# A change to a kernel

A Trainium2 kernel in Tile for eight cores. Each change is traced through the code before it is run; then its result is given, and at the end why.

## The inputs

From the reference program:

~~~python
kernel_name = 'mk_adj_preln_d1_adj_r2_3937d6'
_drawn_inputs = setup_float32
def setup_float32(seed: int=0):
    np.random.seed(seed)
    _w = jnp.asarray
    def _rec_inputs():
        import jax
        import jax.numpy as jnp
        _gk = jax.random.key(0)
        x = 7.22e-05 + 1 * jax.random.normal(jax.random.fold_in(_gk, 1), (8, 2048, 128), jnp.float32)
        _a = jax.random.bernoulli(jax.random.fold_in(_gk, 2), 0.000976562, (2048, 2048))
        _a = jnp.logical_or(_a, jnp.swapaxes(_a, -1, -2))
        _a = jnp.logical_or(_a, jnp.eye(2048, dtype=bool))
        _af = _a.astype(jnp.float32)
        _af = _af * jax.random.uniform(jax.random.fold_in(_gk, 3), (2048, 2048), jnp.float32, 0.05, 0.119748)
        adj = _af
        return (x, adj)
    x, adj = _rec_inputs()
    def _L0_gnn_setup():
        import jax, jax.numpy as jnp
        import numpy as np
        B, N, F_IN, F_OUT = (8, 2048, 128, 128)
        key = jax.random.key(0)
        k1, k2, k3 = jax.random.split(key, 3)
        H = jax.random.normal(k1, (B, N, F_IN), dtype=jnp.float32)
        W = jax.random.normal(k2, (F_IN, F_OUT), dtype=jnp.float32) * (1.0 / np.sqrt(F_IN))
        A = jax.random.normal(k3, (N, N), dtype=jnp.float32) * (1.414 * np.sqrt(2.0 / (N + N)))
        return {'H': H, 'W': W, 'A': A}
    _L0_gnn_all = _L0_gnn_setup()
    _L0_gnn_in = {k: v for k, v in _L0_gnn_all.items() if k in ('W',)}
    del _L0_gnn_all
    return {'x': x, 'adj': adj, 'L0_gnn_W': _L0_gnn_in['W']}
def setup_float32(seed=0):
    import zlib
    import numpy as np
    out = dict(_drawn_inputs(seed))
    spreads = {}
    factors = {}
    for name, (base, spread) in spreads.items():
        noise = np.random.default_rng([zlib.crc32(name.encode()), seed]).standard_normal(out[name].shape)
        drawn = base * np.exp(spread * noise) if base else spread * noise
        out[name] = jnp.asarray(drawn.astype(out[name].dtype))
    for name, factor in factors.items():
        out[name] = (out[name] * factor).astype(out[name].dtype)
    return out
def setup_inputs():
    return {k: jnp.asarray(v).astype(jnp.bfloat16) for k, v in setup_float32(0).items()}
~~~

## The kernel

This version passes the check below.

~~~python
from concourse import bass, mybir
from concourse.libnrt import ArmIdentity, get_dma_mask_from_physical
from concourse.masks import make_identity
F32 = mybir.dt.float32
BF = mybir.dt.bfloat16
ALU = mybir.AluOpType
ACT = mybir.ActivationFunctionType
AX = mybir.AxisListType
ET = mybir.EngineType
B, N, F = 8, 2048, 128
NR = 8
NB = N // NR
T = 16
EPS = 1e-5
N_ARMS = 512
WARM1 = 24
WARM2 = 6
TINY = 1e-37
def input_shard_spec():
    return {"x": (None, ("core_a", "core_b", "hbm"), None)}
def _chip_of(arm):
    base = arm.logical - arm.logical % 8
    first = arm.pa.phys - arm.pa.pnc
    chip = {}
    for k in range(N_ARMS):
        a = ArmIdentity(k, n=N_ARMS)
        if base <= a.logical < base + 8 and a.node_id_4 == arm.node_id_4:
            chip[a.logical - base] = a.pa
    assert len(chip) == 8 and all(p.rid == arm.pa.rid for p in chip.values())
    return chip
def _plan():
    plan = {}
    for k in range(N_ARMS):
        arm = ArmIdentity(k, n=N_ARMS)
        chip = _chip_of(arm)
        masks = {r: get_dma_mask_from_physical(chip[r].phys, chip[0].phys) for r in range(1, NR)}
        plan[arm.logical, arm.node_id_4] = (arm.logical % 8, chip[0], masks)
    return plan
PLAN = _plan()
def kernel(tc, ins, outs):
    nc = tc.nc
    x, adj, W = ins["x"], ins["adj"], ins["L0_gnn_W"]
    out = outs[0]
    from contextlib import ExitStack
    with ExitStack() as st:
        pool = st.enter_context(tc.sbuf_pool(name="sb", bufs=1))
        psp = st.enter_context(tc.psum_pool(name="psp", bufs=8))
        zsp = st.enter_context(tc.sbuf_pool(name="zs", bufs=3))
        def bank():
            return psp.tile([128, 512], F32, name="bank")
        H = [pool.tile([128, T, F], BF, name=f"H{b}") for b in range(B)]
        G = [pool.tile([128, NR, 2 * F], BF, name=f"G{b}") for b in range(B)]
        O = [pool.tile([128, 2 * F], BF, name=f"O{b}") for b in range(B)]
        da = pool.tile([128, T], F32, name="da")
        tcc = st.enter_context(
            tc.collective(
                replica_groups=[list(range(8))],
                shared_outs=[h[:] for h in H] + [g[:] for g in G] + [da[:]],
                sems=20,
            )
        )
        sem_d, sem_lh, sem_lo = tcc.sems[17:20]
        xs = pool.tile([128, B, 2, F], BF, name="xs")
        xf = xs[:].rearrange("p b j f -> p b (j f)")
        xv = x[:, :, :].rearrange("b (p j) f -> p b (j f)", j=2)
        for k in range(2):
            nc.scalar.dma_start(out=xf[:, 2 * k : 2 * k + 2, :], in_=xv[:, 2 * k : 2 * k + 2, :])
        p_sp = nc.sync.partition_id()
        p_dve = nc.vector.partition_id()
        acol = pool.tile([128, T, NB], BF, name="acol")
        arow = [pool.tile([128, N], BF, name=f"arow{i}") for i in range(2)]
        acol_src = adj[:, bass.ds(p_sp * NB, NB)].rearrange("(p t) n -> p t n", t=T)
        for i in range(2):
            nc.sync.dma_start(out=arow[i][:], in_=adj[bass.ds(p_sp * NB + 128 * i, 128), :])
        CUTS = (0, 4, 8, 12, 14, 16)
        for lo, hi in zip(CUTS, CUTS[1:]):
            nc.sync.dma_start(out=acol[:, lo:hi, :], in_=acol_src[:, lo:hi, :])
        nc.sync.dma_start(out=xf[:, 4:8, :], in_=xv[:, 4:8, :])
        w = pool.tile([F, F], BF, name="w")
        nc.sync.dma_start(out=w[:], in_=W[:, :])
        st.enter_context(tc.manual_schedule(engines={ET.DVE, ET.PE, ET.Activation, ET.Pool}))
        ident = pool.tile([128, 128], BF, name="ident")
        make_identity(nc, ident[:])
        ones = pool.tile([128, 128], BF, name="ones")
        nc.vector.memset(ones[:], 1.0)
        junk = pool.tile([128, 256], BF, name="junk")
        nc.vector.memset(junk[:], 0.0)
        def warm(n):
            ps = bank()
            for _ in range(n):
                nc.tensor.matmul(ps[:, 0:NB], ones[:], junk[:], start=True, stop=True)
        epst = pool.tile([128, 1], F32, name="epst")
        nc.vector.memset(epst[:], EPS)
        tiny = pool.tile([128, 1], F32, name="tiny")
        nc.vector.memset(tiny[:], TINY)
        dummy = pool.tile([128, 1], F32, name="dummy")
        nc.scalar.activation(out=dummy[:], in_=epst[:], func=ACT.Sqrt)
        mask = pool.tile([128, 16], F32, name="mask")
        nc.vector.tensor_copy(out=mask[:], in_=ident[:, bass.ds(p_dve * 16, 16)])
        warm(WARM1)
        stt = pool.tile([128, 2 * B, 6], F32, name="stats")
        small = {n: pool.tile([128, 2 * B], F32, name=n) for n in ("ms", "df", "v2", "rs", "nmr")}
        hp = pool.tile([128, B, 2, F], BF, name="hp")
        yn = pool.tile([128, B, 2, F], BF, name="yn")
        def stats(b):
            for j in range(2):
                nc.vector.bn_stats(out=stt[:, 2 * b + j, :], in_=xs[:, b, j, :])
        def moments(b0, b1):
            sl = slice(2 * b0, 2 * b1)
            ms, df, v2, rs, nmr = (small[n][:, sl] for n in ("ms", "df", "v2", "rs", "nmr"))
            q = stt[:, sl, :]
            nc.vector.tensor_tensor(out=df, in0=q[:, :, 1], in1=q[:, :, 4], op=ALU.subtract)
            nc.vector.tensor_tensor(out=v2, in0=q[:, :, 2], in1=q[:, :, 5], op=ALU.add)
            nc.vector.scalar_tensor_tensor(out=df, in0=df, scalar=0.25, in1=df, op0=ALU.mult, op1=ALU.mult)
            nc.vector.tensor_tensor(out=ms, in0=q[:, :, 1], in1=q[:, :, 4], op=ALU.add)
            nc.vector.scalar_tensor_tensor(out=v2, in0=v2, scalar=1.0 / F, in1=df, op0=ALU.mult, op1=ALU.add)
            nc.scalar.activation(out=v2, in_=v2, func=ACT.Sqrt, bias=epst[:])
            nc.vector.reciprocal(out=rs, in_=v2)
            nc.vector.scalar_tensor_tensor(out=nmr, in0=ms, scalar=-0.5, in1=rs, op0=ALU.mult, op1=ALU.mult)
        def norm_act(b):
            for j in range(2):
                k = 2 * b + j
                nc.scalar.activation(
                    out=hp[:, b, j, :], in_=xs[:, b, j, :], func=ACT.Relu,
                    scale=small["rs"][:, k : k + 1], bias=small["nmr"][:, k : k + 1],
                )
        def norm_dve(b0, b1):
            for b in range(b0, b1):
                for j in range(2):
                    k = 2 * b + j
                    nc.vector.tensor_scalar(
                        out=yn[:, b, j, :], in0=xs[:, b, j, :], scalar1=small["rs"][:, k : k + 1],
                        scalar2=small["nmr"][:, k : k + 1], op0=ALU.mult, op1=ALU.add,
                    )
            nc.vector.tensor_scalar(
                out=hp[:, b0:b1, :, :], in0=yn[:, b0:b1, :, :], scalar1=0.0, scalar2=None, op0=ALU.max
            )
        for b in range(4):
            stats(b)
        moments(0, 4)
        norm_dve(0, 2)
        for b in range(2, 4):
            norm_act(b)
        def send_h(b):
            inc = tcc.remote_dma_broadcast_einops(
                H[b][:], hp[:, b, :, :], remote_sem=tcc.sems[b], local_sem=sem_lh,
                repeat="R (q e) j f -> S (R q) (e j) f", sizes={"e": 8, "j": 2},
            )
            tcc.wait_inc(tcc.sems[b], inc, acquire=[H[b][:]])
        send_h(0)
        def half(i):
            return slice(128 * i, 128 * i + 128)
        Sf = pool.tile([128, T * (NB + 1)], BF, name="S")
        S = Sf[:, 0 : T * NB].rearrange("p (t n) -> p t n", n=NB)
        Sdiag = Sf[:, :].rearrange("p (t m) -> p t m", m=NB + 1)[:, :, 0:NB:16]
        banks = [bank() for _ in range(T // 2)]
        def rows(i):
            art = arow[i][:].rearrange("p (m t) -> p m t", t=T)
            for t in range(T):
                c = NB * (t % 2) + 128 * i
                nc.tensor.matmul(
                    banks[t // 2][:, c : c + 128], art[:, :, t], ident[:], start=(i == 0 and t % 2 == 0), stop=False
                )
        def evac(ps, t0, t1, act):
            dst = S[:, t0:t1, :]
            psv = ps.rearrange("p (k n) -> p k n", n=NB)
            if act:
                nc.scalar.activation(out=dst, in_=psv, func=ACT.Relu, scale=0.5)
            else:
                nc.vector.tensor_scalar(out=dst, in0=psv, scalar1=0.5, scalar2=0.0, op0=ALU.mult, op1=ALU.max)
        def cols(c):
            nc.tensor.matmul(banks[c][:], ident[:], acol[:, 2 * c : 2 * c + 2, :], start=False, stop=True)
            if c < T // 2 - 1:
                evac(banks[c][:], 2 * c, 2 * c + 2, c % 2 == 0)
            else:
                for k in range(2):
                    evac(banks[c][:, NB * k : NB * k + NB], 2 * c + k, 2 * c + k + 1, k == 0)
        def degree(c):
            for t in range(2 * c, 2 * c + 2):
                nc.tensor.matmul(dps, ones[:], S[:, t, :], start=(t == 0), stop=(t == T - 1))
        rows(0)
        rows(1)
        dps = bank()[:, 0:NB]
        for c in range(4):
            cols(c)
        degree(0)
        degree(1)
        cols(4)
        cols(5)
        degree(2)
        cols(6)
        degree(3)
        cols(7)
        stats(4)
        stats(5)
        for c in range(4, 8):
            degree(c)
        drec = pool.tile([128, NB], F32, name="drec")
        dsq = pool.tile([128, NB], F32, name="dsq")
        nc.scalar.activation(out=dsq[:], in_=dps, func=ACT.Sqrt, bias=tiny[:])
        dinc = tcc.remote_dma_broadcast_einops(
            da[:], dsq[0:1, :], remote_sem=sem_d, local_sem=sem_lh,
            repeat="R p (q t) -> S (R q p) t", sizes={"t": T, "q": 16},
        )
        tcc.wait_inc(sem_d, dinc, acquire=[da[:]])
        for b in range(1, 4):
            send_h(b)
        warm(WARM2)
        dtm2 = pool.tile([128, T, 16], F32, name="dtm2")
        nc.vector.scalar_tensor_tensor(
            out=dtm2[:], in0=dps.rearrange("p (q t) -> p t q", t=T), scalar=TINY,
            in1=mask[:].unsqueeze(1).to_broadcast([128, T, 16]), op0=ALU.add, op1=ALU.mult,
        )
        nc.vector.tensor_tensor(out=Sdiag, in0=Sdiag, in1=dtm2[:], op=ALU.subtract)
        dl = pool.tile([128, T], F32, name="dl")
        nc.vector.reciprocal(out=dl[:], in_=da[:])
        L = [pool.tile([128, NB], BF, name=f"L{t}") for t in range(T)]
        for t in range(T):
            if t % 3 == 2:
                nc.scalar.activation(out=L[t][:], in_=S[:, t, :], func=ACT.Copy, scale=dl[:, t : t + 1])
            else:
                nc.vector.tensor_scalar(
                    out=L[t][:], in0=S[:, t, :], scalar1=dl[:, t : t + 1], scalar2=None, op0=ALU.mult
                )
        moments(4, 6)
        for b in range(4, 6):
            norm_act(b)
            send_h(b)
        nc.vector.reciprocal(out=drec[:], in_=dsq[:])
        def post(b, z, lo, hi, zs):
            cols_ = slice(2 * lo, 2 * hi)
            nc.vector.scalar_tensor_tensor(
                out=zs[:, cols_], in0=z[:, cols_], scalar=-1.0, in1=drec[:, cols_], op0=ALU.mult, op1=ALU.mult
            )
            y = bank()
            zsv = zs[:, 0 : 2 * hi].rearrange("f (p j) -> f p j", j=2)
            for j in range(2):
                nc.tensor.matmul(y[0:hi, j * F : j * F + F], zsv[:, :, j], w[:], start=True, stop=True)
            nc.vector.scalar_tensor_tensor(
                out=O[b][lo:hi, :], in0=y[lo:hi, 0 : 2 * F], scalar=0.0, in1=xf[lo:hi, b, :],
                op0=ALU.max, op1=ALU.add,
            )
        outv = out[:, :, :].rearrange("b (r p j) f -> b p r (j f)", r=NR, j=2)
        def gather(b, lo, hi, sem, last=False):
            for arm in tc.SwitchCoreId([ET.Pool, ET.SP], n=N_ARMS):
                rank, root, masks = PLAN[arm.logical, arm.node_id_4]
                if rank == 0:
                    nc.sync.dma_start(out=outv[b, lo:hi, 0, :], in_=O[b][lo:hi, :])
                    tcc.wait_inc(sem, sum(m.bit_count() for m in masks.values()), acquire=[G[b][lo:hi, :, :]])
                    nc.sync.dma_start(out=outv[b, lo:hi, 1:, :], in_=G[b][lo:hi, 1:, :])
                else:
                    tcc.remote_dma(
                        G[b][lo:hi, rank, :], O[b][lo:hi, :], remote_sem=sem, local_sem=sem_lo,
                        pid=root.pnc, routing_id=root.rid, dma_engine_mask=masks[rank],
                    )
                    if last:
                        tcc.wait_inc(
                            sem_lo, (B + 1) * masks[rank].bit_count(),
                            acquire_for_writing=[o[:] for o in O], block_collective=True,
                        )
        def zs_tile():
            return zsp.tile([128, NB], BF, name="zs")
        prev = None
        for b in range(B - 1):
            z = bank()
            for t in range(T):
                nc.tensor.matmul(z[:, 0:NB], H[b][:, t, :], L[t][:], start=(t == 0), stop=(t == T - 1))
                if t == 5 and prev is not None:
                    post(b - 1, prev, 0, 128, zs_tile())
                    if b == 1:
                        stats(6)
                        stats(7)
                        moments(6, 8)
                        norm_act(6)
                        norm_act(7)
            if b > 0:
                gather(b - 1, 0, 128, tcc.sems[B + b - 1])
                if b + 5 < B:
                    send_h(b + 5)
            prev = z
        b = B - 1
        zs = zs_tile()
        z = [bank(), bank()]
        for i in range(2):
            for t in range(T):
                nc.tensor.matmul(
                    z[i][:, half(i)], H[b][:, t, :], L[t][:, half(i)], start=(t == 0), stop=(t == T - 1)
                )
                if t == 9:
                    if i == 0:
                        post(b - 1, prev, 0, 128, zs_tile())
                    else:
                        post(b, z[0], 0, 64, zs)
            if i == 0:
                gather(b - 1, 0, 128, tcc.sems[B + b - 1])
        gather(b, 0, 64, tcc.sems[B + b])
        post(b, z[1], 64, 128, zs)
        tcc.wait_inc(
            sem_lh, 9 * nc.gpsimd.remote_dma_broadcast_local_sem_inc,
            acquire_for_writing=[hp[:], dsq[:]], block_collective=True,
        )
        gather(b, 64, 128, tcc.sems[B + b + 1], last=True)
~~~

## The check

Each version is built for the chip and then run in the instruction-level simulator with its race detector on. The run must end, and the outputs must be finite and agree with the reference within bounds. A version can fail by a data race, a semaphore race, a deadlock, NaN or inf, wrong values, a read of memory that it has not written, or a refusal by the build. The simulator fills memory that was never written with NaN and refuses most reads of bytes that still belong to an earlier tile. Tile gives a tile its slot at its first write; tiles of one tag take their slots in the order in which the code first writes them, while other ready work may be reordered; a deadlock over slots is found when the kernel is built.

## Change 1, to the kernel above

~~~diff
--- before.py
+++ after.py
@@ -105,18 +105,28 @@
         def stats(b):
             for j in range(2):
                 nc.vector.bn_stats(out=stt[:, 2 * b + j, :], in_=xs[:, b, j, :])
-        def moments(b0, b1):
+        def moments(b0, b1, eng):
             sl = slice(2 * b0, 2 * b1)
             ms, df, v2, rs, nmr = (small[n][:, sl] for n in ("ms", "df", "v2", "rs", "nmr"))
             q = stt[:, sl, :]
-            nc.vector.tensor_tensor(out=df, in0=q[:, :, 1], in1=q[:, :, 4], op=ALU.subtract)
-            nc.vector.tensor_tensor(out=v2, in0=q[:, :, 2], in1=q[:, :, 5], op=ALU.add)
-            nc.vector.scalar_tensor_tensor(out=df, in0=df, scalar=0.25, in1=df, op0=ALU.mult, op1=ALU.mult)
-            nc.vector.tensor_tensor(out=ms, in0=q[:, :, 1], in1=q[:, :, 4], op=ALU.add)
-            nc.vector.scalar_tensor_tensor(out=v2, in0=v2, scalar=1.0 / F, in1=df, op0=ALU.mult, op1=ALU.add)
+            eng.tensor_tensor(out=df, in0=q[:, :, 1], in1=q[:, :, 4], op=ALU.subtract)
+            eng.tensor_tensor(out=v2, in0=q[:, :, 2], in1=q[:, :, 5], op=ALU.add)
+            eng.scalar_tensor_tensor(out=df, in0=df, scalar=0.25, in1=df, op0=ALU.mult, op1=ALU.mult)
+            eng.tensor_tensor(out=ms, in0=q[:, :, 1], in1=q[:, :, 4], op=ALU.add)
+            eng.scalar_tensor_tensor(out=v2, in0=v2, scalar=1.0 / F, in1=df, op0=ALU.mult, op1=ALU.add)
             nc.scalar.activation(out=v2, in_=v2, func=ACT.Sqrt, bias=epst[:])
+            return ms, v2, rs, nmr
+        def finish(ms, v2, rs, nmr):
             nc.vector.reciprocal(out=rs, in_=v2)
             nc.vector.scalar_tensor_tensor(out=nmr, in0=ms, scalar=-0.5, in1=rs, op0=ALU.mult, op1=ALU.mult)
+        def norm_pool(b):
+            for j in range(2):
+                k = 2 * b + j
+                nc.gpsimd.tensor_scalar(
+                    out=yn[:, b, j, :], in0=xs[:, b, j, :], scalar1=small["rs"][:, k : k + 1],
+                    scalar2=small["nmr"][:, k : k + 1], op0=ALU.mult, op1=ALU.add,
+                )
+            nc.gpsimd.tensor_scalar(out=hp[:, b, :, :], in0=yn[:, b, :, :], scalar1=0.0, scalar2=None, op0=ALU.max)
         def norm_act(b):
             for j in range(2):
                 k = 2 * b + j
@@ -137,10 +147,9 @@
             )
         for b in range(4):
             stats(b)
-        moments(0, 4)
+        finish(*moments(0, 4, nc.vector))
         norm_dve(0, 2)
-        for b in range(2, 4):
-            norm_act(b)
+        norm_act(2)
         def send_h(b):
             inc = tcc.remote_dma_broadcast_einops(
                 H[b][:], hp[:, b, :, :], remote_sem=tcc.sems[b], local_sem=sem_lh,
@@ -148,15 +157,17 @@
             )
             tcc.wait_inc(tcc.sems[b], inc, acquire=[H[b][:]])
         send_h(0)
+        send_h(1)
+        norm_pool(3)
         def half(i):
             return slice(128 * i, 128 * i + 128)
         Sf = pool.tile([128, T * (NB + 1)], BF, name="S")
         S = Sf[:, 0 : T * NB].rearrange("p (t n) -> p t n", n=NB)
         Sdiag = Sf[:, :].rearrange("p (t m) -> p t m", m=NB + 1)[:, :, 0:NB:16]
         banks = [bank() for _ in range(T // 2)]
-        def rows(i):
+        def rows(i, lo, hi):
             art = arow[i][:].rearrange("p (m t) -> p m t", t=T)
-            for t in range(T):
+            for t in range(lo, hi):
                 c = NB * (t % 2) + 128 * i
                 nc.tensor.matmul(
                     banks[t // 2][:, c : c + 128], art[:, :, t], ident[:], start=(i == 0 and t % 2 == 0), stop=False
@@ -170,19 +181,18 @@
                 nc.vector.tensor_scalar(out=dst, in0=psv, scalar1=0.5, scalar2=0.0, op0=ALU.mult, op1=ALU.max)
         def cols(c):
             nc.tensor.matmul(banks[c][:], ident[:], acol[:, 2 * c : 2 * c + 2, :], start=False, stop=True)
-            if c < T // 2 - 1:
-                evac(banks[c][:], 2 * c, 2 * c + 2, c % 2 == 0)
-            else:
-                for k in range(2):
-                    evac(banks[c][:, NB * k : NB * k + NB], 2 * c + k, 2 * c + k + 1, k == 0)
+            evac(banks[c][:], 2 * c, 2 * c + 2, c % 2 == 0)
         def degree(c):
             for t in range(2 * c, 2 * c + 2):
                 nc.tensor.matmul(dps, ones[:], S[:, t, :], start=(t == 0), stop=(t == T - 1))
-        rows(0)
-        rows(1)
+        rows(0, 0, T)
+        rows(1, 0, 11)
         dps = bank()[:, 0:NB]
-        for c in range(4):
-            cols(c)
+        cols(0)
+        cols(1)
+        rows(1, 11, T)
+        cols(2)
+        cols(3)
         degree(0)
         degree(1)
         cols(4)
@@ -203,8 +213,9 @@
             repeat="R p (q t) -> S (R q p) t", sizes={"t": T, "q": 16},
         )
         tcc.wait_inc(sem_d, dinc, acquire=[da[:]])
-        for b in range(1, 4):
+        for b in range(2, 4):
             send_h(b)
+        late = moments(4, 6, nc.gpsimd)
         warm(WARM2)
         dtm2 = pool.tile([128, T, 16], F32, name="dtm2")
         nc.vector.scalar_tensor_tensor(
@@ -216,16 +227,18 @@
         nc.vector.reciprocal(out=dl[:], in_=da[:])
         L = [pool.tile([128, NB], BF, name=f"L{t}") for t in range(T)]
         for t in range(T):
+            if t == 6:
+                finish(*late)
+                norm_pool(5)
             if t % 3 == 2:
                 nc.scalar.activation(out=L[t][:], in_=S[:, t, :], func=ACT.Copy, scale=dl[:, t : t + 1])
             else:
                 nc.vector.tensor_scalar(
                     out=L[t][:], in0=S[:, t, :], scalar1=dl[:, t : t + 1], scalar2=None, op0=ALU.mult
                 )
-        moments(4, 6)
-        for b in range(4, 6):
-            norm_act(b)
-            send_h(b)
+        norm_act(4)
+        send_h(4)
+        send_h(5)
         nc.vector.reciprocal(out=drec[:], in_=dsq[:])
         def post(b, z, lo, hi, zs):
             cols_ = slice(2 * lo, 2 * hi)
@@ -240,12 +253,12 @@
                 out=O[b][lo:hi, :], in0=y[lo:hi, 0 : 2 * F], scalar=0.0, in1=xf[lo:hi, b, :],
                 op0=ALU.max, op1=ALU.add,
             )
+            nc.scalar.dma_start(out=outv[b, lo:hi, 0, :], in_=O[b][lo:hi, :])
         outv = out[:, :, :].rearrange("b (r p j) f -> b p r (j f)", r=NR, j=2)
         def gather(b, lo, hi, sem, last=False):
             for arm in tc.SwitchCoreId([ET.Pool, ET.SP], n=N_ARMS):
                 rank, root, masks = PLAN[arm.logical, arm.node_id_4]
                 if rank == 0:
-                    nc.sync.dma_start(out=outv[b, lo:hi, 0, :], in_=O[b][lo:hi, :])
                     tcc.wait_inc(sem, sum(m.bit_count() for m in masks.values()), acquire=[G[b][lo:hi, :, :]])
                     nc.sync.dma_start(out=outv[b, lo:hi, 1:, :], in_=G[b][lo:hi, 1:, :])
                 else:
@@ -265,14 +278,15 @@
             z = bank()
             for t in range(T):
                 nc.tensor.matmul(z[:, 0:NB], H[b][:, t, :], L[t][:], start=(t == 0), stop=(t == T - 1))
-                if t == 5 and prev is not None:
+                if t == (15 if b == 1 else 5) and prev is not None:
+                    if b == 2:
+                        norm_act(6)
+                        norm_act(7)
                     post(b - 1, prev, 0, 128, zs_tile())
                     if b == 1:
                         stats(6)
                         stats(7)
-                        moments(6, 8)
-                        norm_act(6)
-                        norm_act(7)
+                        finish(*moments(6, 8, nc.gpsimd))
             if b > 0:
                 gather(b - 1, 0, 128, tcc.sems[B + b - 1])
                 if b + 5 < B:
~~~

### Trace

1. Hunks in diff order.
   - `moments` takes `eng` and returns tiles. The new `finish` holds the reciprocal and the `nmr` step. The new `norm_pool` writes `yn[:, b]` and `hp[:, b]` on GpSimd.
   - First half: `finish(*moments(0, 4, nc.vector))`, `norm_act(2)` only, then `send_h(1)` early and `norm_pool(3)`.
   - `rows` gets `lo, hi`; `rows(1)` is split at t = 11; `cols(7)` evacuates once.
   - `send_h` runs for 2 and 3 after `dinc`; `late = moments(4, 6, nc.gpsimd)`.
   - In the L loop at t = 6: `finish(*late)`, `norm_pool(5)`. After it: `norm_act(4)`, `send_h(4)`, `send_h(5)`.
   - `post` ends with a store from the ACT queue, and rank 0's own store leaves `gather`.
   - Main loop: post(0) moves to t = 15 of b = 1, and `norm_act(6)` and `norm_act(7)` move to b = 2.

2. GpSimd operands. `moments(4, 6, nc.gpsimd)` reads `stt` and writes `df`, `v2`, `ms`; `norm_pool` reads `xs`, `rs`, `nmr` and writes `yn`, `hp`. All are SBUF tiles, so the PSUM prohibition is not met. Every operand starts on the same partition and covers 128 partitions, so each core handles its own 16 and consecutive Pool instructions cross no core boundary. Whether the builder accepts every ALU form on GpSimd is not printed; nothing here shows a refusal.

3. Early norms. `moments(0, 4, nc.vector)` and `finish` fill columns 0 to 7 of `rs` and `nmr`. `norm_dve(0, 2)` writes hp 0 and 1, `norm_act(2)` hp 2, `norm_pool(3)` hp 3 from columns 6 and 7. `send_h(1)` reads hp 1, written by `norm_dve`. `send_h(2)` and `send_h(3)` follow their writers. This closes.

4. The PSUM split. `rows(0, 0, T)` gives `start=True` at even t, one per bank; odd t finds cleared bits and overwrites. `rows(1, 0, 11)` covers t = 0..10, reaching bank 5 at columns 128..255. `cols(0)` and `cols(1)` need t = 0..3 of both halves, already issued. `rows(1, 11, T)` then covers t = 11..15 in banks 5, 6 and 7 before `cols(2)` through `cols(7)`. None of these later matmuls has `start`, so the Trainium skill's PSUM rule makes them add where bits are set. Bank 5's cleared bits are set by `rows(0)` on its own columns, and no later start touches it.

5. Bank slots. The tag "bank" has eight slots. Warm takes one, the eight `banks` follow, and `dps` is first written at `degree(0)`, after `evac` of `banks[0]` has been issued on ACT. The order of first writes is unchanged. `cols(7)` evacuates 512 columns into `S[:, 14:16, :]` on DVE, and `degree(7)` follows it. No cycle appears.

6. Batches 4 and 5. `stats(4)` and `stats(5)` run before `degree(4)`. Pool moments fill columns 8..11, ACT takes the square root, and `finish(*late)` on DVE at t = 6 precedes `norm_pool(5)`. `norm_act(4)` reads columns 8 and 9. `send_h(4)` and `send_h(5)` follow both. Program order contains each writer before its reader.

7. Local count. Sends: 0, 1, 2, 3, 4, 5, then 6 and 7 from `send_h(b + 5)` at b = 1 and 2, plus `dinc`: nine, matching `9 * nc.gpsimd.remote_dma_broadcast_local_sem_inc`. Each `tcc.sems[b]` has one send and one wait. `sem_lo` still receives nine gathers: seven full batches plus two halves, and `B + 1` is 9.

8. The moved store. `outv[b, lo:hi, 0, :]` is now written by every core. Could non-root cores spoil the root's result? The printed code sends peers' results into the root's `G` and lets only the root write the other seven blocks, which fits an `out` per core; the allocation itself is not printed. On the root, block 0 and blocks `1:` are disjoint. `O[b][lo:hi, :]` is written just before the DMA and only read afterwards. `outv` is bound before the first call to `post`. No fault is shown.

9. Main loop by hand.
   - b = 0: `prev` is None; no gather.
   - b = 1: at t = 15 `post(0)` runs, then `stats(6)`, `stats(7)`, `finish(*moments(6, 8, nc.gpsimd))`. After the t loop, `gather(0, ...)`, and since 1 + 5 < 8, `send_h(6)`.
   - b = 2: at t = 5 `norm_act(6)`, `norm_act(7)`, `post(1)`. After the t loop, `gather(1, ...)` and `send_h(7)`.
   
   Batch 7 is normalised before its send. Batch 6 is not: `send_h(6)` closes iteration 1 while the only writer of `hp[:, 6]`, `norm_act(6)`, stands in iteration 2. In the passing version it stood at t = 5 of b = 1, before the send.

10. Does another instruction write `hp[:, 6]` earlier? `norm_dve(0, 2)` covers 0 and 1; `norm_act(2)`, `norm_pool(3)`, `norm_act(4)` and `norm_pool(5)` cover 2 to 5. None reaches 6. The send therefore has no producer to wait for, and its source holds unwritten bytes unless the later ACT write overtakes it.

11. What orders the later write against that read? The send's completion on the source side counts on `local_sem=sem_lh`. Its only wait is the final `wait_inc(sem_lh, 9 * ...)` with `acquire_for_writing=[hp[:], dsq[:]]`, long after b = 2. A dependence of `norm_act(6)` on the Pool instruction would cover only the issuing of the transfer. The Trainium skill on DMA says that a transfer's data phase is known finished only through its full semaphore count. So ACT's write of `hp[:, 6, j, :]` and the transfer's read of the same bytes are unordered, on every core.

12. Timing of the two symptoms. In b = 1 the Pool does moments, gather, then the send. ACT needs the square root and DVE's `finish`, and two short activations then write hp 6. The transfer has roughly a microsecond before its first byte on the software path, so both accesses lie close together. If the read comes first, it takes unwritten bytes; matmuls consume `H[6]` only at b = 6, well after the conflicting write. A check at the transfer's own read could name the unwritten bytes sooner.

13. Remaining places. ACT's new DMA triggers wait for O from DVE, whose predecessors do not wait on later ACT work. `zs` keeps three slots in the same order. No other fault appears.

14. Weighing. The misplaced `norm_act(6)` after `send_h(6)` is certain in the code. It gives a write into a source of an in-flight transfer with no wait between, and also a possible read of unwritten bytes and NaN. The unordered pair is there on every schedule and shows at b = 2, before `H[6]` is used, so a data race on `hp[:, 6]` is forecast first; an unwritten read or NaN is next.

Verdict before the run: it fails with a data race (chance of passing: 4 in 100).

### Result

The version was refused by the build.

~~~text
ValueError: I-322: Engine Pool is invalid for TensorScalarPtr instruction. Must be DVE. A scalar_tensor_tensor runs only on the Vector engine (DVE), and the compiler refuses the program. Use nc.vector.scalar_tensor_tensor
~~~

## Trying a fix

The message names a `scalar_tensor_tensor` on Pool and says that it runs only on DVE. `late = moments(4, 6, nc.gpsimd)` and `finish(*moments(6, 8, nc.gpsimd))` pass `nc.gpsimd` as `eng`; two of the five `eng` lines in `moments` are that operation, writing `df` and `v2`. The change from `nc.vector` to `eng` on those lines set it off. The repair can put both on DVE; the three `tensor_tensor` lines can stay on Pool. Editing inside `moments` mends both calls. Step 9's separate order fault would remain: `send_h(6)` ends iteration 1, but `norm_act(6)` first stands in iteration 2. It can follow `finish` at b = 1; `norm_act(7)` can stay at b = 2, before `send_h(7)`.

~~~diff
--- before.py
+++ after.py
@@ -112,7 +112,7 @@
             eng.tensor_tensor(out=df, in0=q[:, :, 1], in1=q[:, :, 4], op=ALU.subtract)
             eng.tensor_tensor(out=v2, in0=q[:, :, 2], in1=q[:, :, 5], op=ALU.add)
-            eng.scalar_tensor_tensor(out=df, in0=df, scalar=0.25, in1=df, op0=ALU.mult, op1=ALU.mult)
+            nc.vector.scalar_tensor_tensor(out=df, in0=df, scalar=0.25, in1=df, op0=ALU.mult, op1=ALU.mult)
             eng.tensor_tensor(out=ms, in0=q[:, :, 1], in1=q[:, :, 4], op=ALU.add)
-            eng.scalar_tensor_tensor(out=v2, in0=v2, scalar=1.0 / F, in1=df, op0=ALU.mult, op1=ALU.add)
+            nc.vector.scalar_tensor_tensor(out=v2, in0=v2, scalar=1.0 / F, in1=df, op0=ALU.mult, op1=ALU.add)
             nc.scalar.activation(out=v2, in_=v2, func=ACT.Sqrt, bias=epst[:])
             return ms, v2, rs, nmr
@@ -281,5 +281,4 @@
                 if t == (15 if b == 1 else 5) and prev is not None:
                     if b == 2:
-                        norm_act(6)
                         norm_act(7)
                     post(b - 1, prev, 0, 128, zs_tile())
@@ -288,4 +287,5 @@
                         stats(7)
                         finish(*moments(6, 8, nc.gpsimd))
+                        norm_act(6)
             if b > 0:
                 gather(b - 1, 0, 128, tcc.sems[B + b - 1])
~~~

No `scalar_tensor_tensor` remains on Pool, and each `hp[:, b]` now has its writer before its send. Tile orders the new Pool to DVE handovers through `df` and `v2`; no tile, send or count is added. The remaining risks are a refusal of the Pool `tensor_scalar` forms, or a fault in the store that every core now issues from the ACT queue, either of which the first refusal could have hidden. The message names neither, so a pass is likely. Chance of passing: 84 in 100.

The patched version passed the check.

The run confirms that the build accepts the patched version and that its outputs agree; it was not run on a chip. The patch cures the refusal. It gives up Pool for the two fused lines of batches 4 to 7 and the later place of `norm_act(6)`. Moving `send_h(6)` behind `norm_act(6)` in iteration 2 is another place to mend that order. No run tested the order hunks alone.

## Why change 1 failed

A `scalar_tensor_tensor` runs only on the Vector engine; the rule comes from the build's message. Before the change both fused lines of `moments` were written `nc.vector.scalar_tensor_tensor`, which protected them.

A second rule was at stake: a send must stand after the write of its source in program order. In the passing kernel `norm_act(6)` stood at t = 5 of b = 1, before `send_h(6)`. The build stopped before that fault could be simulated.

On a chip. The build refuses this version, so no program exists and nothing reaches a chip.

The trace in hindsight. Step 2 went wrong. It checked memory spaces, partitions and cores, then closed on "Whether the builder accepts every ALU form on GpSimd is not printed; nothing here shows a refusal." That took the absence of a printed rule as permission. The diff showed `eng.scalar_tensor_tensor` called with `nc.gpsimd`, while the passing kernel issued that operation only through `nc.vector`. That was a reason for doubt; the restriction itself is stated only by the message.

Steps 9 and 10 found a real second fault in the order of the code. The patched version does not have it, and its symptom in the simulator was never seen. Step 14 ranked a data race first, although a refusal by the build precedes every run. Step 13's "No other fault appears" is false, because the two Pool `scalar_tensor_tensor` lines were still there. The verdict was right that the version fails and wrong about how.

To carry over. When a helper gains an engine argument, check each operation in it against every engine passed: `scalar_tensor_tensor` is accepted only on the Vector engine, so for a Pool call it must stay on `nc.vector` or be split into operations that Pool accepts.
